# A change to a kernel

A Trainium2 kernel in raw Bass. Each change is traced through the code before it is run; then its result is given, and at the end why.

## The inputs

From the reference program:

~~~python
kernel_name = 'mk_macaron_d4_jaxref_r8_44bd70'
~~~

The reference program's inputs, by name, type and shape:

~~~text
L0_attn_x: float32 [4, 1024, 128]
L0_attn_w_qkv: float32 [384, 128]
L0_attn_b_qkv: float32 [384]
L0_attn_w_out: float32 [128, 128]
L0_attn_b_out: float32 [128]
L0_ffn_w1_w: float32 [512, 128]
L0_ffn_w1_s: float32 [512]
L0_ffn_w2_w: float32 [512, 128]
L0_ffn_w2_s: float32 [512]
L0_ffn_h1_w: float32 [512, 512]
L0_ffn_h1_s: float32 [512]
L0_ffn_h2_w: float32 [512, 512]
L0_ffn_h2_s: float32 [512]
L0_ffn_w3_w: float32 [128, 512]
L0_ffn_w3_s: float32 [128]
L1_attn_in_proj_w: float32 [512, 128]
L1_attn_conv_w: float32 [256, 1, 4]
L1_attn_conv_b: float32 [256]
L1_attn_x_proj_w: float32 [32, 256]
L1_attn_dt_proj_w: float32 [256, 256]
L1_attn_dt_proj_b: float32 [256]
L1_attn_out_proj_w: float32 [128, 256]
L1_attn_A_log: float32 [16]
L1_attn_D_param: float32 [256]
L1_ffn_gate_w: float32 [8, 128]
L1_ffn_gate_b: float32 [8]
L1_ffn_w1: float32 [8, 128, 128]
L1_ffn_b1: float32 [8, 128]
L1_ffn_w2: float32 [8, 128, 128]
L1_ffn_b2: float32 [8, 128]
L1_ffn_w3: float32 [8, 128, 128]
L1_ffn_b3: float32 [8, 128]
L2_attn_in_proj_w: float32 [256, 128]
L2_attn_conv_w: float32 [128, 2]
L2_attn_conv_b: float32 [128]
L2_attn_x_proj_w: float32 [96, 128]
L2_attn_dt_proj_w: float32 [128, 64]
L2_attn_dt_proj_b: float32 [128]
L2_attn_A_log: float32 [128, 16]
L2_attn_Dp: float32 [128]
L2_attn_out_proj_w: float32 [128, 128]
L2_attn_mnorm_g: float32 [128]
L2_attn_mnorm_b: float32 [128]
L2_attn_n1_g: float32 [128]
L2_attn_n1_b: float32 [128]
L2_attn_n2_g: float32 [128]
L2_attn_n2_b: float32 [128]
L2_attn_n3_g: float32 [128]
L2_attn_n3_b: float32 [128]
L2_attn_ffn_w1: float32 [512, 128]
L2_attn_ffn_w2: float32 [128, 512]
L2_attn_fe_w: float32 [128, 128]
L2_attn_fe_b: float32 [128]
L2_ffn_router_w: float32 [128, 8]
L2_ffn_w1: float32 [8, 128, 128]
L2_ffn_w2: float32 [8, 128, 128]
L2_ffn_shared_gate_up: float32 [128, 256]
L2_ffn_shared_down: float32 [128, 128]
L2_ffn_shared_gate_w: float32 [128, 1]
L3_attn_Wq: float32 [128, 128]
L3_attn_Wk: float32 [128, 128]
L3_attn_Wv: float32 [128, 128]
L3_attn_Wp: float32 [128, 128]
L3_attn_bp: float32 [128]
L3_attn_conv_w: float32 [128, 3]
L3_attn_conv_b: float32 [128]
L3_ffn_Wr: float32 [8, 128]
L3_ffn_br: float32 [8]
L3_ffn_W1: float32 [8, 512, 128]
L3_ffn_b1: float32 [8, 512]
L3_ffn_W2: float32 [8, 128, 512]
L3_ffn_b2: float32 [8, 128]
L3_ffn_gamma: float32 [128]
L3_ffn_beta: float32 [128]
~~~

## The kernel

This version passes the check below. Parts that the changes do not touch are left out, as marked.

~~~python
import concourse.bass as bass
from concourse import mybir
from collections import namedtuple
P = 128
T = 4096
NB, S = 4, 1024
C = 512
NC_ = T // C
TILE = 128
TPC = C // TILE
NH, HD = 16, 8
E8 = 8
# ... lines 13 to 59 left out
at_score at_exp at_pv at_acc
nat_in ones_set neg_exp neg_ready
gate_mm gate_step gate_pow gate_turn gate_out
gt_in0 gt_in1 gt_in2 gt_in3 gt_in4 gt_in5
native_in bias_mm bias_sum bias_turn bias_out gk_in0 gk_in1
m1_z1 m1_h1 m1_lo1 m1_z2 m1_wt m1_z3 m1_done
# ... lines 66 to 72 stand in the diff
Sems = namedtuple("Sems", SEMS)
Norm = namedtuple("Norm", "at key src ready pair dst free gain bias pace", defaults=(1.0,))
def weave(programs):
    parts = []
    for part in programs:
        at = next(part, None)
        if at is not None:
            parts.append([at, len(parts), part])
    while parts:
        first = min(parts)
        at = next(first[2], None)
        if at is None:
# ... lines 85 to 87 left out
def ring(uses, places):
    out, before = {}, {}
    for i, (_, key, release) in enumerate(sorted(uses, key=lambda u: u[0])):
        place = places[i % len(places)]
        out[key] = (place, before.get(place))
        before[place] = release
        out["end", place] = release
    return out
def build(nc, x_t, w0, w1, w2, w3, n0, n1, n2, n3, rw, cols, rows, mats, rope, zero, out):
    place = [nc.sbuf_base + 63 & ~63]
    def at(name, shape, dt, offset=None):
# ... lines 99 to 101 left out
        where = place[0] if offset is None else offset
        if offset is None:
# ... lines 104 to 124 left out
    ones = at("ones", [P, P], F32)
# ... lines 126 to 147 left out
    wa_t = at("mamba_tiles", [P, 32, C], F32, wa)
# ... lines 149 to 164 left out
    w1n = at("mamba1_weights", [P, N1_COLS], F32, nat)
# ... lines 166 to 168 left out
    psum = nc.alloc_psum_tensor("banks", [P, 8, C], F32)
# ... lines 170 to 181 left out
    def chunk(c):
        return X[:, c * C:(c + 1) * C]
# ... lines 184 to 191 left out
        eng.matmul(o, wh, hi, start=first, stop=False)
        eng.matmul(o, wl, hi, start=False, stop=False)
        return eng.matmul(o, wh, lo, start=False, stop=last)
    on_pe, on_act, on_dve, on_pool, on_sp = [], [], [], [], []
    x_ready = [lambda c=c: (x_in[c], 16) for c in range(NC_)]
    norms, xn_uses = [], []
# ... lines 198 to 207 left out
    def sp_setup(eng):
# ... lines 209 to 214 left out
        for c in range(NC_):
            yield 0.1 + (0 if c < 2 else 8 + c)
            eng.dma_start(chunk(c), x_t[:, c * C:(c + 1) * C]).then_inc(x_in[c], 16)
    def dve_setup(eng):
# ... lines 219 to 222 left out
        eng.memset(ones[:, :], 1.0).then_inc(s.const_ready)
# ... lines 224 to 256 left out
    def norm_banks():
        out, before = [], {}
# ... lines 259 to 279 left out
        for n, (m, (b, _)) in enumerate(zip(norms, norm_banks())):
# ... lines 281 to 301 left out
        for n, (m, (b, _)) in enumerate(zip(norms, norm_banks())):
# ... lines 303 to 313 left out
        for n, (m, (b, _)) in enumerate(zip(norms, norm_banks())):
# ... lines 315 to 321 left out
        for n, (m, (b, _)) in enumerate(zip(norms, norm_banks())):
# ... lines 323 to 338 left out
        for n, (m, (b, _)) in enumerate(zip(norms, norm_banks())):
# ... lines 340 to 363 left out
    def sp_stage(eng):
        for k, (when, before, dst, src) in enumerate(staged):
# ... lines 366 to 368 left out
            for sem, value in before():
                eng.wait_ge(sem, value)
            eng.dma_start(staging_tile(k, src)[1], src).then_inc(wl_in[k % 2], 16)
    def dve_stage(eng):
        for k, (when, before, dst, src) in enumerate(staged):
            yield when + 3.5
            eng.wait_ge(wl_in[k % 2], 16 * (k // 2 + 1))
            for sem, value in before():
# ... lines 377 to 391 left out
        x_ready[c] = lambda: (s.ffn_done, i + 1)
# ... lines 393 to 451 left out
    def act_ffn_ghi(eng):
        for i in range(len(ffn_b)):
            for f in range(4):
# ... lines 455 to 461 left out
                eng.activation(pair_a(f)[0], gate_tile(q), ACT.Copy).then_inc(s.ffn_ghi)
# ... lines 463 to 531 left out
    def dve_ffn_last(eng):
        for i in range(len(ffn_b)):
            yield ffn_last_at(i) + 3.0
            xs = chunk(i % NC_)
# ... lines 536 to 567 left out
    items = []
# ... lines 569 to 619 left out
    def pe_ring(eng):
        for n, (when, key) in enumerate(items):
# ... lines 622 to 624 left out
            bank = ring_bank(n)
            kind = key[0]
            if kind == "proj":
                _, b, half, side, table = key
# ... lines 629 to 634 left out
            elif kind == "v":
                _, b, half = key
# ... lines 637 to 639 left out
            elif kind == "search":
                _, g, m = key
# ... lines 642 to 655 left out
            elif kind == "out":
                _, b, half = key
                eng.wait_ge(s.ring_free, ring_no["num", b, half] + 1)
                z = eng.matmul(bank, w0n[:, N0["o"]:N0["o"] + P], fin, start=True, stop=True)
            else:
                _, b, half = key
# ... lines 662 to 666 left out
    def dve_ring(eng):
        for n, (when, key) in enumerate(items):
            yield when + 1.2
            eng.wait_ge(s.ring_pe, n + 1)
            bank = ring_bank(n)
            kind = key[0]
            if kind == "proj":
                _, b, half, side, table = key
# ... lines 675 to 681 left out
            elif kind == "v":
                _, b, half = key
# ... lines 684 to 693 left out
            elif kind == "search":
                _, g, m = key
# ... lines 696 to 704 left out
            elif kind == "turn":
                eng.tensor_scalar(low_of(key[1]), bank[0:32, 0:TILE], -1.0, None, ALU.mult).then_inc(s.ring_free)
            elif kind == "den":
                _, b, half = key
                if 2 * b + half:
                    eng.wait_ge(s.ring_pe, ring_no["out", (2 * b + half - 1) // 2, 1 - half] + 1)
                eng.reciprocal(fin, bank).then_inc(s.ring_free)
            elif kind == "num":
                eng.wait_ge(s.ring_free, n)
                eng.tensor_tensor(fin, bank, fin, ALU.mult).then_inc(s.ring_free)
            else:
                xs = chunk(2 * key[1] + key[2])
# ... lines 717 to 735 left out
    def act_turned(eng):
        for t, b, half, side, when in turns():
# ... lines 738 to 741 left out
            eng.activation(parts_t[:, t % 2, 0, :], turned(t, 0), ACT.Copy).then_inc(s.at_hi)
            yield when + 6.0
            eng.wait_ge(s.at_rest, t + 1)
            eng.activation(parts_t[:, t % 2, 1, :], turned(t, 1), ACT.Copy).then_inc(s.at_mid)
    def sp_turned(eng):
        for t, b, half, side, when in turns():
            yield when + 8.2
            eng.wait_ge(s.at_parts, t + 1)
            for part in range(3):
                eng.dma_start(parts_d[b, side, part, :, half * C:half * C + C],
                              parts_t[:, t % 2, part, :]).then_inc(part_out[t % 2], 16)
# ... lines 753 to 857 left out
        x_ready[c] = lambda c=c: (s.ring_free, ring_no["out", c // 2, c % 2] + 1)
# ... lines 859 to 902 left out
    def sp_native(eng):
# ... lines 904 to 906 left out
        eng.dma_start(w1n[:, :], n1).then_inc(s.nat_in, 16)
# ... lines 908 to 983 left out
    def dve_gates(eng):
        step, pows = 0, 0
        for n, (when, kind, key) in enumerate(gated):
# ... lines 987 to 996 left out
            if kind == "l2":
# ... lines 998 to 1000 left out
                eng.wait_ge(s.gate_step, step + 2)
# ... lines 1002 to 1005 left out
            else:
                eng.tensor_tensor(lg, both[:, :, E8:2 * E8], row("br1" if kind == "l1" else "br3"), ALU.add).then_inc(s.gate_step)
                yield at_ + 0.4
                eng.wait_ge(s.gate_step, step + 1)
# ... lines 1010 to 1012 left out
            if kind != "l3":
                yield at_ + 0.4
                eng.wait_ge(s.gate_step, step)
                eng.tensor_reduce(line(n, 0), lg, AX.X, ALU.max).then_inc(s.gate_step)
                yield at_ + 0.8
                eng.wait_ge(s.gate_step, step + 1)
                eng.tensor_tensor(grid(n, 1), lg, every(line(n, 0)), ALU.subtract).then_inc(s.gate_step)
                step, pows = step + 2, pows + (2 if kind == "l2" else 1)
# ... lines 1021 to 1024 left out
                eng.wait_ge(s.gate_step, step + 1)
                eng.reciprocal(line(n, 1), line(n, 1)).then_inc(s.gate_step)
                yield at_ + 4.4
                eng.wait_ge(s.gate_step, step + 2)
# ... lines 1029 to 1031 left out
            for k, g0 in ((0, 2), (1, 6)):
# ... lines 1033 to 1035 left out
                eng.wait_ge(s.gate_step, step)
                eng.tensor_reduce(line(n, 2 + k), src, AX.X, ALU.max).then_inc(s.gate_step)
                yield at_ + 0.8
                eng.wait_ge(s.gate_step, step + 1)
                eng.tensor_tensor(code, src, every(line(n, 2 + k)), ALU.is_equal).then_inc(s.gate_step)
                yield at_ + 1.2
                eng.wait_ge(s.gate_step, step + 2)
                eng.tensor_tensor(code, code, row("code"), ALU.mult).then_inc(s.gate_step)
                yield at_ + 1.6
                eng.wait_ge(s.gate_step, step + 3)
                eng.tensor_reduce(first, code, AX.X, ALU.max).then_inc(s.gate_step)
                yield at_ + 2.0
                eng.wait_ge(s.gate_step, step + 4)
                eng.tensor_tensor(mark, code, every(first), ALU.is_equal).then_inc(s.gate_step)
                step, at_ = step + 5, at_ + 2.0
                if k == 0:
                    yield at_ + 0.4
                    eng.wait_ge(s.gate_step, step)
                    eng.scalar_tensor_tensor(out=grid(n, 10), in0=mark, scalar=NEG, in1=lg, op0=ALU.mult,
                                             op1=ALU.add).then_inc(s.gate_step)
                    step, at_ = step + 1, at_ + 0.4
            yield at_ + 0.4
            eng.wait_ge(s.gate_step, step)
            if kind == "l1":
# ... lines 1060 to 1064 left out
                eng.wait_ge(s.gate_step, step + 2)
                eng.tensor_tensor(gate, one, two, ALU.add).then_inc(s.gate_step)
                step += 3
            elif kind == "l2":
                eng.tensor_tensor(one, one, two, ALU.add).then_inc(s.gate_step)
                yield at_ + 0.8
                eng.wait_ge(s.gate_step, step + 1)
# ... lines 1072 to 1075 left out
                eng.wait_ge(s.gate_step, step + 3)
                eng.reciprocal(gate[:, :, 8], line(n, 6)).then_inc(s.gate_step)
                step += 4
            else:
                eng.tensor_tensor(line(n, 5), line(n, 3), line(n, 2), ALU.subtract).then_inc(s.gate_step)
                step, pows = step + 1, pows + 1
# ... lines 1082 to 1085 left out
                eng.wait_ge(s.gate_step, step + 1)
                eng.reciprocal(line(n, 6), line(n, 6)).then_inc(s.gate_step)
                yield at_ + 3.2
                eng.wait_ge(s.gate_step, step + 2)
# ... lines 1090 to 1092 left out
                eng.wait_ge(s.gate_step, step + 3)
                eng.tensor_tensor(two, two, every(line(n, 5)), ALU.mult).then_inc(s.gate_step)
                yield at_ + 4.0
                eng.wait_ge(s.gate_step, step + 5)
# ... lines 1097 to 1111 left out
    on_pe.append(pe_gates)
    on_pool.append(pool_gates)
    on_dve.append(dve_gates)
# ... lines 1115 to 1126 left out
    def sp_spread(eng):
        for u, (when, key, e, _) in enumerate(spread):
# ... lines 1129 to 1137 left out
    def plan_moe(key, kind, c, begin, xp_release, keep=None):
        at_ = begin - 32.0
        norms.append(Norm(at_, key, lambda: chunk(c), x_ready[c], xp_release, None, None, None, None))
        if keep is not None:
            xn_uses.append((at_, key, keep))
# ... lines 1143 to 1150 left out
    M1_US, M1_CHUNK = 2.7, 23.0
    m1_at = []
    def plan_moe1(begin):
        for c in range(NC_):
            cc = len(m1_at)
            m1_at.append(begin + M1_CHUNK * c)
            plan_moe(("m1", cc), "l1", c, m1_at[cc], lambda cc=cc: (s.m1_z1, E8 * (cc + 1)))
            for e in range(E8):
                u = E8 * cc + e
                assert len(spread) == m1_u(u)
                spread.append((m1_at[cc] + M1_US * e + 7.2, ("m1", cc), e, (s.m1_z3, u + 1)))
            x_ready[c] = lambda cc=cc: (s.m1_done, cc + 1)
    def m1_items(after):
        for cc, begin in enumerate(m1_at):
            for e in range(E8):
                yield E8 * cc + e, cc, e, begin + M1_US * e + after
    def sp_m1_rows(eng):
        for cc, begin in enumerate(m1_at):
            yield begin - 1.7
            n = gate_no["m1", cc]
# ... lines 1171 to 1175 left out
            eng.dma_start(gk_of(cc), gates_d[n, 0:E8 * C].rearrange("(e k) -> e k", k=C)).then_inc((s.gk_in0, s.gk_in1)[cc % 2], 16)
    def pe_m1_first(eng):
        for k, cc, e, when in m1_items(0.0):
            yield when
            if e == 0:
                eng.wait_ge(*paired(("m1", cc)))
# ... lines 1182 to 1188 stand in the diff
            split_mm(eng, psum[:, 2 + k % 2, :], parts(w1r, 2 * e * P), hi, lo, True, True).then_inc(s.m1_z1)
    def act_m1_first(eng):
        for k, cc, e, when in m1_items(1.2):
            yield when
            eng.wait_ge(s.m1_z1, k + 1)
            if k == 0:
# ... lines 1195 to 1199 left out
            eng.activation(h1_of(k), psum[:, 2 + k % 2, :], ACT.Relu, bias=col("l1b1", e)).then_inc(s.m1_h1)
    def dve_m1_first(eng):
        for k, cc, e, when in m1_items(3.0):
            yield when
            eng.wait_ge(s.m1_h1, k + 1)
            hi, lo = p1_of(k)
            eng.tensor_tensor(lo, h1_of(k), hi.bitcast(F32), ALU.subtract).then_inc(s.m1_lo1)
    def pe_m1_second(eng):
        for k, cc, e, when in m1_items(5.4):
            yield when
# ... lines 1210 to 1218 stand in the diff
            hi, lo = p1_of(k)
            split_mm(eng, psum[:, 4 + k % 2, :], parts(w1r, (2 * e + 1) * P), hi, lo, True, True).then_inc(s.m1_z2)
    def dve_m1_weighed(eng):
        for k, cc, e, when in m1_items(6.8):
            yield when
            if k == 0:
# ... lines 1225 to 1228 left out
            eng.scalar_tensor_tensor(out=gt_of(u), in0=psum[:, 4 + k % 2, :], scalar=bias1[:, 1, e:e + 1], in1=gt_of(u),
                                     op0=ALU.max, op1=ALU.mult).then_inc(s.m1_wt)
    def pe_m1_third(eng):
        for k, cc, e, when in m1_items(9.6):
            yield when
            if e == 0:
                if k == 0:
                    eng.wait_ge(s.ffn_done, 2 * NC_)
# ... lines 1237 to 1243 stand in the diff
            eng.matmul(psum[:, 6, :], w1k[:, e, :], gt_of(m1_u(k)), start=False, stop=e == E8 - 1).then_inc(s.m1_z3)
    def dve_m1_x(eng):
        for cc, begin in enumerate(m1_at):
            yield begin + M1_US * (E8 - 1) + 11.0
            xs = chunk(cc % NC_)
            eng.wait_ge(s.m1_z3, E8 * (cc + 1))
            eng.tensor_tensor(xs, psum[:, 6, :], xs, ALU.add).then_inc(s.m1_done)
    on_sp += [sp_m1_rows]
    on_pe += [pe_m1_first, pe_m1_second, pe_m1_third]
    on_act += [act_m1_first]
# ... lines 1254 to 1261 stand in the diff
    MA_PE = numbered("in0 in1 gate0 gate1 dt0 dt1 bc bs bg out")
# ... lines 1263 to 1313 stand in the diff
        for i in range(NC_):
# ... lines 1315 to 1324 stand in the diff
                count += 1
                for d in range(1, 4):
                    w = col("m1conv", 2 * (3 - d) + blk)
                    eng.wait_ge(s.ma_conv, count)
                    whole = eng.scalar_tensor_tensor(out=t[:, d:C], in0=v[:, 0:C - d], scalar=w, in1=t[:, d:C], op0=ALU.mult,
                                                     op1=ALU.add)
                    if c % 2:
                        head = eng.scalar_tensor_tensor(out=t[:, 0:d], in0=tails[:, c - 1, blk, 3 - d:3], scalar=w,
                                                        in1=t[:, 0:d], op0=ALU.mult, op1=ALU.add)
                    else:
                        head = whole
                    if d < 3:
                        head.then_inc(s.ma_conv)
                        count += 1
                    else:
                        head.then_inc(ma_dve(i, f"conv{blk}")[0])
    def pe_ma_back(eng):
# ... lines 1342 to 1444 stand in the diff
        for c in range(NC_):
            cc = len(m2_at)
            m2_at.append(begin + M2_CHUNK * c)
            plan_moe(("m2", cc), "l2", c, m2_at[cc], lambda cc=cc: (s.m2_z1, 10 * (cc + 1)))
            for e in range(9):
# ... lines 1450 to 1452 left out
            x_ready[c] = lambda cc=cc: (s.m2_done, cc + 1)
    def m2_items(after, shared=0.0):
        for cc, begin in enumerate(m2_at):
            for e in range(9):
                yield 9 * cc + e, cc, e, begin + M2_US * e + after + (shared if e == 8 else 0.0)
    def pe_m2_first(eng):
        for k, cc, e, when in m2_items(0.0):
# ... lines 1460 to 1465 left out
            if z < 2:
                eng.wait_ge(s.m1_h1, 127 + z)
            elif k == 72:
                eng.wait_ge(s.m2_h, 72)
                eng.wait_ge(*mb_dve(7, "yd"))
            elif k == 73:
                eng.wait_ge(s.m2_up, 8)
                eng.wait_ge(s.st_h, NS * NC_)
            elif e == 1:
                eng.wait_ge(s.m2_up, cc)
            elif e == 0:
# ... lines 1477 to 1508 left out
    def pe_m2_second(eng):
        for k, cc, e, when in m2_items(5.0, 1.0):
            yield when
            if e == 0:
                if cc:
                    eng.wait_ge(s.m2_done, cc)
                else:
                    eng.wait_ge(s.m1_wt, 127)
# ... lines 1517 to 1522 left out
    def dve_m2_x(eng):
        for cc, begin in enumerate(m2_at):
            yield begin + M2_US * 8 + 7.6
            xs = chunk(cc % NC_)
            eng.wait_ge(s.m2_z2, 9 * (cc + 1))
            eng.tensor_tensor(xs, psum[:, 4, :], xs, ALU.add).then_inc(s.m2_done)
    on_pe += [pe_m2_first, pe_m2_second]
    on_act += [act_m2_first]
    on_dve += [dve_m2_weighed, dve_m2_x]
    plan_moe2(m1_at[-1] + M1_CHUNK + 9.0)
    LANES = 4
# ... lines 1534 to 1537 left out
    MB_PE = numbered("x z d bc dt out f0 f1 f2 f3 g fe")
    MB_ACT = numbered("tail silu sz d b0 abs b1 exp ln b2 oc l0 l1 l2 l3")
    MB_DVE = numbered("conv r0 m r1 dl u yd yz addm k0 k1 k2 k3 addf fb x")
    def mb_pe(i, name):
        return (s.mb_pe0, s.mb_pe1, s.mb_pe2, s.mb_pe3)[i % LANES], len(MB_PE) * (i // LANES) + MB_PE[name]
    def mb_act(i, name):
        return (s.mb_act0, s.mb_act1, s.mb_act2, s.mb_act3)[i % LANES], len(MB_ACT) * (i // LANES) + MB_ACT[name]
    def mb_dve(i, name):
        return (s.mb_dve0, s.mb_dve1, s.mb_dve2, s.mb_dve3)[i % LANES], len(MB_DVE) * (i // LANES) + MB_DVE[name]
    def lane_tile(i, n):
        return wa_t[:, 3 * n + i % LANES, :] if i % LANES < 3 else main[:, n, :]
# ... lines 1549 to 1554 left out
    def dl_of(i):
        return wa_t[:, 9 + i % 2, :]
    def u_of(i):
        return wa_t[:, 11 + i % 2, :]
    def bc_of(i):
        return wa_t[:, 13 + i % 2, :].bitcast(BF16)[:, 0:C]
    rest_t, d64 = wa_t[:, 15, :], wa_t[0:64, 16, :]
    def da_of(q):
        return wa_t[:, 17 + q % 6, :]
    def cc_of(q):
        return wa_t[:, 23 + q % 4, :]
    def zb_of(q):
        return psum[:, 7 if q % 2 else 3, :]
    def hid_of(o):
        return wa_t[:, 27 + o, :]
    MISC = (("x", 30.0, "dve", "conv"), ("z", 31.5, "act", "sz"), ("d", 39.0, "act", "d"), ("bc", 42.5, "dve", "r0"),
# ... lines 1571 to 1573 left out
    for i in range(NC_):
        for name, after, who, step in MISC:
            misc.append((mb_at[i] + after, (i, name),
                         (lambda i=i, step=step: mb_dve(i, step)) if who == "dve" else (lambda i=i, step=step: mb_act(i, step))))
    misc_at = ring(misc, (5, 6))
    def mb_misc_end(bank):
        return misc_at["end", bank]()
    def misc_bank(i, name):
        return psum[:, misc_at[i, name][0], :]
    for i, c in enumerate(ACROSS):
        t0 = mb_at[i]
        norms.append(Norm(t0, ("s", i), lambda c=c: chunk(c), x_ready[c], None, lambda i=i: src_of(i),
                          (lambda i=i: mb_dve(i - LANES, "x")) if i >= LANES else (lambda: ma_dve(7, "x")), None, None, PACE))
        norms.append(Norm(t0 + 14.0, ("h", i), lambda i=i: src_of(i), lambda i=i: normed(("s", i)), None, None, None,
                          col("n1g"), col("n1b"), PACE))
        xn_uses.append((t0 + 14.0, ("h", i), lambda i=i: mb_pe(i, "z")))
        norms.append(Norm(t0 + 133.5, ("m", i), lambda i=i: sz_of(i), lambda i=i: mb_act(i, "oc"), None, None, None,
                          col("mg"), col("mb"), PACE))
        xn_uses.append((t0 + 133.5, ("m", i), lambda i=i: mb_dve(i, "addm")))
        norms.append(Norm(t0 + 152.0, ("f", i), lambda i=i: src_of(i), lambda i=i: mb_dve(i, "addm"), None, None, None,
                          col("n2g"), col("n2b"), PACE))
        xn_uses.append((t0 + 152.0, ("f", i), lambda i=i: mb_pe(i, "f3")))
        norms.append(Norm(t0 + 205.0, ("e", i), lambda i=i: src_of(i), lambda i=i: mb_dve(i, "addf"), None, None, None,
                          col("n3g"), col("n3b"), PACE))
        xn_uses.append((t0 + 205.0, ("e", i), lambda i=i: mb_pe(i, "fe")))
        x_ready[c] = lambda i=i: mb_dve(i, "x")
    def mb_lanes(part):
        return [lambda eng, lane=lane: part(eng, range(lane, NC_, LANES)) for lane in range(LANES)]
    def pe_mb(eng, chunks):
        for i in chunks:
            for name, after, _, _ in MISC:
                yield mb_at[i] + after
                bank = misc_bank(i, name)
                free = misc_at[i, name][1]
                if free is not None:
                    eng.wait_ge(*free())
                elif misc_at[i, name][0] == 5:
                    eng.wait_ge(s.m1_wt, 128)
                else:
                    eng.wait_ge(s.m1_done, 16)
                if name == "x":
                    eng.wait_ge(*normed(("h", i)))
                    z = eng.matmul(bank, w2n[:, 0:P], xn(("h", i)), start=True, stop=True)
                elif name == "z":
                    z = eng.matmul(bank, w2n[:, P:2 * P], xn(("h", i)), start=True, stop=True)
                elif name == "d":
                    eng.wait_ge(*mb_act(i, "silu"))
                    z = eng.matmul(bank[0:64, :], w2n[:, N2["xdt"]:N2["xdt"] + 64], xc_of(i), start=True, stop=True)
                elif name == "bc":
                    z = eng.matmul(bank[0:96, :], w2n[:, N2["xbc"]:N2["xbc"] + 96], xc_of(i), start=True, stop=True)
                elif name == "dt":
                    eng.wait_ge(*mb_act(i, "d"))
                    z = eng.matmul(bank, w2n[0:64, N2["dt"]:N2["dt"] + P], d64, start=True, stop=True)
                elif name == "out":
                    eng.wait_ge(*mb_dve(i, "yz"))
                    z = eng.matmul(bank, w2n[:, N2["o"]:N2["o"] + P], xc_of(i), start=True, stop=True)
                elif name == "g":
                    eng.wait_ge(*mb_dve(i, "k3"))
                    for o in range(4):
                        w = N2["f2"] + o * P
                        z = eng.matmul(bank, w2n[:, w:w + P], hid_of(o), start=o == 0, stop=o == 3)
                elif name == "fe":
                    eng.wait_ge(*normed(("e", i)))
                    z = eng.matmul(bank, w2n[:, N2["fe"]:N2["fe"] + P], xn(("e", i)), start=True, stop=True)
                else:
# ... lines 1639 to 1641 left out
                    z = eng.matmul(bank, w2n[:, w:w + P], xn(("f", i)), start=True, stop=True)
                z.then_inc(mb_pe(i, name)[0])
    def act_mb(eng, chunks):
        for i in chunks:
# ... lines 1646 to 1649 left out
            eng.activation(tails[:, c, 0, 3:4], misc_bank(i, "x")[:, C - 1:C], ACT.Copy).then_inc(sem)
# ... lines 1651 to 1655 left out
            if i >= LANES:
                eng.wait_ge(*mb_dve(i - LANES, "x"))
# ... lines 1658 to 1662 left out
            eng.activation(d64, misc_bank(i, "d")[0:64, :], ACT.Copy).then_inc(sem)
            yield t0 + 45.0
            eng.wait_ge(*mb_pe(i, "bc"))
            if i >= 2:
                eng.wait_ge(s.st_zc, NS * (i - 1))
            eng.activation(bcb[0:96, :], misc_bank(i, "bc")[0:96, :], ACT.Copy).then_inc(sem)
# ... lines 1669 to 1675 left out
            eng.activation(bcb[32:64, :], rest_t[32:64, :], ACT.Copy)
            eng.activation(bcb[64:96, :], rest_t[64:96, :], ACT.Copy).then_inc(sem)
# ... lines 1678 to 1685 left out
            eng.activation(bcb[64:96, :], rest_t[64:96, :], ACT.Copy).then_inc(sem)
            yield t0 + 132.0
            eng.wait_ge(*mb_pe(i, "out"))
            eng.activation(sz_of(i), misc_bank(i, "out"), ACT.Copy).then_inc(sem)
            for o in range(4):
# ... lines 1691 to 1694 left out
                eng.activation(hid_of(o), misc_bank(i, f"f{o}"), ACT.Copy, scale=0.01).then_inc(sem)
    def dve_mb(eng, chunks):
        for i in chunks:
# ... lines 1698 to 1702 left out
            if i >= LANES:
                eng.wait_ge(*mb_pe(i - LANES, "out"))
# ... lines 1705 to 1708 left out
            if c % 2:
                eng.wait_ge(*mb_act(ACROSS.index(c - 1), "tail"))
# ... lines 1711 to 1717 left out
            eng.tensor_tensor(rest_t[0:96, :], misc_bank(i, "bc")[0:96, :], bcb[0:96, :], ALU.subtract).then_inc(sem)
# ... lines 1719 to 1755 left out
            eng.tensor_tensor(chunk(c), chunk(c), src, ALU.add).then_inc(sem)
    def state_items(after):
        for i in range(NC_):
            for n in range(NS):
                yield NS * i + n, i, n, mb_at[i] + STATES_AT + STATE_US * n + after
    M2_FIRST_GATES = 2 * NC_ * GATE_STEPS["l1"] + NC_ * GATE_STEPS["l2"]
    def act_state_da(eng):
# ... lines 1763 to 1771 left out
    def pe_state_zb(eng):
        for q, i, n, when in state_items(-1.6):
# ... lines 1774 to 1776 left out
            elif q == 1:
# ... lines 1778 to 1784 left out
    def dve_state_db(eng):
# ... lines 1786 to 1791 left out
    def dve_state_scan(eng):
        for q, i, n, when in state_items(1.4):
# ... lines 1794 to 1797 left out
            if c % 2:
                eng.wait_ge(s.st_keep, NS * ACROSS.index(c - 1) + n + 1)
# ... lines 1800 to 1807 left out
    def pe_state_zc(eng):
# ... lines 1809 to 1816 left out
    def act_state_cc(eng):
        for q, i, n, when in state_items(1.8):
# ... lines 1819 to 1822 left out
            eng.activation(cc_of(q), psum[:, 4, :], ACT.Copy).then_inc(s.st_cc)
# ... lines 1824 to 1829 left out
    def pe_state_sum(eng):
        for q, i, n, when in state_items(6.4):
            yield when
            if n == 0:
                if i:
                    eng.wait_ge(*mb_dve(i - 1, "yd"))
                else:
                    eng.wait_ge(s.m2_h, 72)
            eng.wait_ge(s.st_y, q + 1)
            eng.matmul(psum[:, 2, :], ident, cc_of(q), start=n == 0, stop=n == NS - 1).then_inc(s.st_acc)
    on_pe += [*mb_lanes(pe_mb), pe_state_zb, pe_state_zc, pe_state_sum]
    on_act += [*mb_lanes(act_mb), act_state_da, act_state_cc]
    on_dve += [*mb_lanes(dve_mb), dve_state_db, dve_state_scan]
    on_pool += [pool_state_keep, pool_state_y]
    plan_moe2(mb_at[-1] + 150.0)
    M3_US, M3_CHUNK = 1.4, 47.0
    m3_at = []
    w3_base = len(staged)
    for e in range(E8):
        stage_weights(m2_at[NC_] + 84.0 + 10.0 * e, 5.0, lambda: (mb_dve(7, "x"),),
                      in_pieces(w3r[:, e, :, :], w3[e], L3W_COLS))
    def plan_moe3(begin):
        for c in range(NC_):
# ... lines 1853 to 1860 left out
            norms.append(Norm(t0 + 54.0, ("y", cc), lambda cc=cc: xn(("m3", cc)),
                              lambda cc=cc: (s.moe_add, E8 * (cc + 1)), None, lambda cc=cc: xn(("m3", cc)), None,
                              col("l3g"), col("l3be")))
            x_ready[c] = lambda cc=cc: (s.m3_done, cc + 1)
    def m3_blocks(after):
        for cc, begin in enumerate(m3_at):
            for e in range(E8):
                for f in range(4):
                    j = 4 * (E8 * cc + e) + f
                    yield j, cc, e, f, begin + M3_US * (4 * e + f) + after
# ... lines 1871 to 1874 left out
    def pe_m3_first(eng):
        for j, cc, e, f, when in m3_blocks(0.0):
# ... lines 1877 to 1883 left out
            elif j == 1:
# ... lines 1885 to 1910 left out
    def pe_m3_second(eng):
        for j, cc, e, f, when in m3_blocks(4.2):
# ... lines 1913 to 1916 left out
            elif f == 0 and k == 1:
                eng.wait_ge(*mb_misc_end(5))
            elif f == 0:
# ... lines 1920 to 1944 left out
    def dve_m3_x(eng):
        for cc, begin in enumerate(m3_at):
            yield begin + 54.0 + NORM_US
            xs = chunk(cc % NC_)
# ... lines 1949 to 2036 left out
    def act_la(eng):
        for b in range(NB):
            t0 = la_at[b]
            for half in range(2):
# ... lines 2041 to 2046 left out
                eng.activation(v, psum[:, 3, :], ACT.Copy).then_inc(s.la_act)
# ... lines 2048 to 2050 left out
    def dve_la(eng):
        for b in range(NB):
# ... lines 2053 to 2088 left out
            for half in range(2):
# ... lines 2090 to 2096 left out
                if half:
                    yield t0 + 30.0
                    eng.wait_ge(*la_pe(b, "p0"))
                    xs = chunk(2 * b)
# ... lines 2101 to 2108 left out
            xs = chunk(2 * b + 1)
# ... lines 2110 to 2115 left out
    norms.sort(key=lambda m: m.at)
# ... lines 2117 to 2120 left out
    xp_at.update(ring([(m.at, m.key, m.pair) for m in pairs], range(2)))
    def sp_out(eng):
        yield 1e6
        for c in range(NC_):
            eng.wait_ge(*x_ready[c]())
            eng.dma_start(out[:, c * C:(c + 1) * C], chunk(c)).then_inc(s.out_done, 16)
        eng.wait_ge(s.out_done, 16 * NC_)
    on_sp.append(sp_out)
    with nc.Block() as block:
        @block.sync
        def _(eng):
            weave([part(eng) for part in on_sp])
        @block.tensor
        def _(eng):
            weave([part(eng) for part in on_pe])
        @block.scalar
        def _(eng):
            weave([part(eng) for part in on_act])
        @block.vector
        def _(eng):
            weave([part(eng) for part in on_dve])
        @block.gpsimd
        def _(eng):
# ... lines 2144 to 2218 left out
~~~

## The check

Each version is built for the chip and then run in the instruction-level simulator with its race detector on. The run must end, and the outputs must be finite and agree with the reference within bounds. A version can fail by a data race, a semaphore race, a deadlock, NaN or inf, wrong values, a read of memory that it has not written, or a refusal by the build. The simulator fills memory that was never written with NaN and refuses most reads of bytes that still belong to an earlier tile.

## Change 1, to the kernel above

~~~diff
--- before.py
+++ after.py
@@ -66,7 +66,7 @@
 m2_z1 m2_h m2_up m2_wt m2_z2 m2_done
 m3_z1 m3_h m3_lo m3_z2 m3_done
 moe_wt moe_add
-ma_conv ma_pe0 ma_pe1 ma_pe2 ma_act0 ma_act1 ma_act2 ma_dve0 ma_dve1 ma_dve2
+ma_conv ma_pe0 ma_pe1 ma_pe2 ma_pe3 ma_act0 ma_act1 ma_act2 ma_act3 ma_dve0 ma_dve1 ma_dve2 ma_dve3
 mb_conv mb_pe0 mb_pe1 mb_pe2 mb_pe3 mb_act0 mb_act1 mb_act2 mb_act3 mb_dve0 mb_dve1 mb_dve2 mb_dve3
 st_da st_zb st_db st_h st_keep st_zc st_cc st_y st_acc
 la_pe la_act la_dve""".split()
@@ -1182,7 +1182,9 @@
             if k == 0:
                 eng.wait_ge(s.wl_lo, w1_count)
             if k == 64:
-                eng.wait_ge(*ma_act(7, "sz1"))
+                eng.wait_ge(*ma_dve(7, "gm"))
+            if k == 65:
+                eng.wait_ge(*ma_act(7, "g"))
             if k >= 2:
                 eng.wait_ge(s.m1_h1, k - 1)
             hi, lo = pair_of(("m1", cc))
@@ -1210,9 +1212,9 @@
             if k == 0:
                 eng.wait_ge(s.ffn_g, 8 * NC_)
             if k == 64:
-                eng.wait_ge(*ma_dve(7, "gm"))
+                eng.wait_ge(*ma_dve(7, "m0"))
             if k == 65:
-                eng.wait_ge(*ma_act(7, "g"))
+                eng.wait_ge(*ma_dve(7, "x"))
             if k >= 2:
                 eng.wait_ge(s.m1_wt, k - 1)
             eng.wait_ge(s.m1_lo1, k + 1)
@@ -1237,7 +1239,7 @@
                 else:
                     eng.wait_ge(s.m1_done, cc)
                 if k == 64:
-                    eng.wait_ge(*ma_dve(7, "x"))
+                    eng.wait_ge(*ma_dve(7, "ct"))
                 eng.wait_ge((s.gk_in0, s.gk_in1)[cc % 2], 16 * (cc // 2 + 1))
                 eng.matmul(psum[:, 6, :], bias1_rows[:, :], gk_of(cc), start=True, stop=False)
             eng.wait_ge(s.m1_wt, k + 1)
@@ -1254,8 +1256,8 @@
     on_dve += [dve_m1_first, dve_m1_weighed, dve_m1_x]
     plan_moe1(T_B + 4.0)
     ACROSS = (0, 2, 4, 6, 1, 3, 5, 7)
-    MA_US = 25.0
-    T_MA = m1_at[-1] + M1_CHUNK + 2.0
+    MA_US, MA_LANES = 21.0, 4
+    T_MA = m1_at[-1] + 21.0
     ma_at = [T_MA + MA_US * i for i in range(NC_)]
     def numbered(names):
         return {name: n + 1 for n, name in enumerate(names.split())}
@@ -1263,51 +1265,58 @@
     MA_ACT = numbered("tail0 tail1 silu0 sz0 silu1 sz1 abs0 abs1 exp0 exp1 ln0 ln1 bt g")
     MA_DVE = numbered("conv0 conv1 m0 m1 m0a dt0 m1a dt1 ct gm y0a y0 y1a y1 x")
     def ma_pe(i, name):
-        return (s.ma_pe0, s.ma_pe1, s.ma_pe2)[i % 3], len(MA_PE) * (i // 3) + MA_PE[name]
+        return (s.ma_pe0, s.ma_pe1, s.ma_pe2, s.ma_pe3)[i % MA_LANES], len(MA_PE) * (i // MA_LANES) + MA_PE[name]
     def ma_act(i, name):
-        return (s.ma_act0, s.ma_act1, s.ma_act2)[i % 3], len(MA_ACT) * (i // 3) + MA_ACT[name]
+        return (s.ma_act0, s.ma_act1, s.ma_act2, s.ma_act3)[i % MA_LANES], len(MA_ACT) * (i // MA_LANES) + MA_ACT[name]
     def ma_dve(i, name):
-        return (s.ma_dve0, s.ma_dve1, s.ma_dve2)[i % 3], len(MA_DVE) * (i // 3) + MA_DVE[name]
+        return (s.ma_dve0, s.ma_dve1, s.ma_dve2, s.ma_dve3)[i % MA_LANES], len(MA_DVE) * (i // MA_LANES) + MA_DVE[name]
     for i, c in enumerate(ACROSS):
-        norms.append(Norm(ma_at[i] - 14.0, ("ma", i), lambda c=c: chunk(c), x_ready[c], None, None, None, None, None))
-        xn_uses.append((ma_at[i] - 14.0, ("ma", i), lambda i=i: ma_pe(i, "gate1")))
+        norms.append(Norm(ma_at[i] - 15.0, ("ma", i), lambda c=c: chunk(c), x_ready[c], None, None, None, None, None, 1.25))
+        xn_uses.append((ma_at[i] - 15.0, ("ma", i), lambda i=i: ma_pe(i, "gate1")))
         x_ready[c] = lambda i=i: ma_dve(i, "x")
     def ma_tile(i, name):
-        return wa_t[:, 8 * (i % 3) + ("xc0", "xc1", "sz0", "sz1", "a0", "m0", "a1", "m1").index(name), :]
+        return wa_t[:, 8 * (i % MA_LANES) + ("xc0", "xc1", "sz0", "sz1", "a0", "m0", "a1", "m1").index(name), :]
+    MA_BANKS = {2: (("in0", 0.0, "dve", "conv0"), ("gate0", 6.8, "act", "sz0"), ("bs", 31.0, "dve", "gm")),
+                3: (("in1", 1.0, "dve", "conv1"), ("gate1", 10.2, "act", "sz1"), ("bg", 35.0, "act", "g")),
+                4: (("dt0", 13.2, "dve", "m0"),), 5: (("dt1", 15.2, "dve", "m1"), ("out", 46.5, "dve", "x")),
+                6: (("bc", 17.5, "dve", "ct"),)}
+    MA_STEP = {name: (bank, after) for bank, uses in MA_BANKS.items() for name, after, _, _ in uses}
+    ma_bank = {}
+    for bank, uses in MA_BANKS.items():
+        ma_bank.update(ring([(ma_at[i] + after, (i, name), (ma_dve if who == "dve" else ma_act)(i, step))
+                             for i in range(NC_) for name, after, who, step in uses], (bank,)))
+    def ma_bank_free(i, name):
+        before = ma_bank[i, name][1]
+        return {2: (s.m1_h1, 64), 3: (s.m1_h1, 64), 4: (s.m1_wt, 64), 5: (s.m1_wt, 64),
+                6: (s.m1_done, 8)}[MA_STEP[name][0]] if before is None else before
     def pe_ma_front(eng):
         for i in range(NC_):
-            for step, name, bank in ((0.0, "in0", 2), (1.1, "in1", 3), (5.5, "gate0", 2), (9.0, "gate1", 3)):
-                yield ma_at[i] + step
+            for name in ("in0", "in1", "gate0", "gate1"):
+                bank, after = MA_STEP[name]
+                yield ma_at[i] + after
                 if name == "in0":
                     if i == 0:
                         eng.wait_ge(s.nat_in, 48)
-                        eng.wait_ge(s.m1_h1, 64)
-                    else:
-                        eng.wait_ge(*ma_act(i - 1, "sz0"))
                     eng.wait_ge(*normed(("ma", i)))
-                elif name == "in1":
-                    if i:
-                        eng.wait_ge(*ma_act(i - 1, "sz1"))
-                else:
-                    eng.wait_ge(*ma_dve(i, "conv0" if name == "gate0" else "conv1"))
+                eng.wait_ge(*ma_bank_free(i, name))
                 w = N1["in"] + {"in0": 0, "in1": 1, "gate0": 2, "gate1": 3}[name] * P
                 eng.matmul(psum[:, bank, :], w1n[:, w:w + P], xn(("ma", i)), start=True, stop=True).then_inc(ma_pe(i, name)[0])
     def act_ma_front(eng):
         for i in range(NC_):
             for blk in range(2):
-                yield ma_at[i] + 1.6 + 1.1 * blk
+                yield ma_at[i] + 1.9 + 1.1 * blk
                 eng.wait_ge(*ma_pe(i, f"in{blk}"))
                 eng.activation(tails[:, ACROSS[i], blk, 0:3], psum[:, 2 + blk, C - 3:C],
                                ACT.Copy).then_inc(ma_act(i, f"tail{blk}")[0])
             for blk in range(2):
                 t, z = ma_tile(i, f"xc{blk}"), ma_tile(i, f"sz{blk}")
-                yield ma_at[i] + 5.4 + 3.4 * blk
+                yield ma_at[i] + 6.6 + 3.4 * blk
                 eng.wait_ge(*ma_dve(i, f"conv{blk}"))
                 eng.activation(t, t, ACT.Silu, bias=col("m1cb", blk)).then_inc(ma_act(i, f"silu{blk}")[0])
-                yield ma_at[i] + 6.9 + 3.4 * blk
+                yield ma_at[i] + 8.8 + 3.4 * blk
                 eng.wait_ge(*ma_pe(i, f"gate{blk}"))
-                if i >= 3:
-                    eng.wait_ge(*ma_dve(i - 3, "x"))
+                if i >= MA_LANES:
+                    eng.wait_ge(*ma_dve(i - MA_LANES, "x"))
                 eng.activation(z, psum[:, 2 + blk, :], ACT.Silu).then_inc(ma_act(i, f"sz{blk}")[0])
     def dve_ma_conv(eng):
         count = 0
@@ -1315,10 +1324,10 @@
             c = ACROSS[i]
             for blk in range(2):
                 t, v = ma_tile(i, f"xc{blk}"), psum[:, 2 + blk, :]
-                yield ma_at[i] + 2.2 + 3.3 * blk
+                yield ma_at[i] + 2.6 + 3.4 * blk
                 eng.wait_ge(*ma_act(i, f"tail{blk}"))
-                if i >= 3:
-                    eng.wait_ge(*ma_pe(i - 3, "out"))
+                if i >= MA_LANES:
+                    eng.wait_ge(*ma_pe(i - MA_LANES, "out"))
                 if c % 2 and blk == 0:
                     eng.wait_ge(*ma_act(ACROSS.index(c - 1), "tail1"))
                 eng.tensor_scalar(t, v, col("m1conv", 6 + blk), None, ALU.mult).then_inc(s.ma_conv)
@@ -1342,103 +1351,100 @@
         for i in range(NC_):
             xc0, xc1 = ma_tile(i, "xc0"), ma_tile(i, "xc1")
             for o in range(2):
-                yield ma_at[i] + 10.5 + 2.1 * o
-                if i == 0:
-                    eng.wait_ge(s.m1_wt, 64)
-                else:
-                    eng.wait_ge(*(ma_dve(i - 1, "gm") if o == 0 else ma_act(i - 1, "g")))
+                yield ma_at[i] + MA_STEP[f"dt{o}"][1]
+                eng.wait_ge(*ma_bank_free(i, f"dt{o}"))
                 eng.wait_ge(*ma_act(i, "silu1"))
                 for k, x in enumerate((xc0, xc1)):
                     w = N1["dt"] + k * 2 * P + o * P
                     z = eng.matmul(psum[:, 4 + o, :], w1n[:, w:w + P], x, start=k == 0, stop=k == 1)
                 z.then_inc(ma_pe(i, f"dt{o}")[0])
-            yield ma_at[i] + 14.7
-            if i == 0:
-                eng.wait_ge(s.m1_done, 8)
-            else:
-                eng.wait_ge(*ma_dve(i - 1, "x"))
+            yield ma_at[i] + MA_STEP["bc"][1]
+            eng.wait_ge(*ma_bank_free(i, "bc"))
             for k, x in enumerate((xc0, xc1)):
                 for half in range(2):
                     w = N1["x"] + k * 32 + half * 16
                     z = eng.matmul(psum[32 * half:32 * half + 16, 6, :], w1n[:, w:w + 16], x, start=k == 0, stop=k == 1,
                                    tile_position=(0, 32 * half))
             z.then_inc(ma_pe(i, "bc")[0])
-            yield ma_at[i] + 21.6
+            yield ma_at[i] + MA_STEP["bs"][1]
+            eng.wait_ge(*ma_bank_free(i, "bs"))
             eng.wait_ge(*ma_dve(i, "dt1"))
-            eng.matmul(psum[:, 4, :], ones[:, :], ma_tile(i, "m0"), start=True, stop=False)
-            eng.matmul(psum[:, 4, :], ones[:, :], ma_tile(i, "m1"), start=False, stop=True).then_inc(ma_pe(i, "bs")[0])
-            yield ma_at[i] + 23.8
+            eng.matmul(psum[:, 2, :], ones[:, :], ma_tile(i, "m0"), start=True, stop=False)
+            eng.matmul(psum[:, 2, :], ones[:, :], ma_tile(i, "m1"), start=False, stop=True).then_inc(ma_pe(i, "bs")[0])
+            yield ma_at[i] + MA_STEP["bg"][1]
+            eng.wait_ge(*ma_bank_free(i, "bg"))
             eng.wait_ge(*ma_dve(i, "ct"))
-            eng.matmul(psum[:, 5, :], ones[0:16, :], ma_tile(i, "a1")[0:16, :], start=True, stop=True).then_inc(ma_pe(i, "bg")[0])
-            yield ma_at[i] + 30.0
+            eng.matmul(psum[:, 3, :], ones[0:16, :], ma_tile(i, "a1")[0:16, :], start=True, stop=True).then_inc(ma_pe(i, "bg")[0])
+            yield ma_at[i] + MA_STEP["out"][1]
+            eng.wait_ge(*ma_bank_free(i, "out"))
             eng.wait_ge(*ma_dve(i, "y1"))
             for k, x in enumerate((xc0, xc1)):
                 w = N1["o"] + k * P
-                z = eng.matmul(psum[:, 6, :], w1n[:, w:w + P], x, start=k == 0, stop=k == 1)
+                z = eng.matmul(psum[:, 5, :], w1n[:, w:w + P], x, start=k == 0, stop=k == 1)
             z.then_inc(ma_pe(i, "out")[0])
     def act_ma_back(eng):
         for i in range(NC_):
             a0, a1 = ma_tile(i, "a0"), ma_tile(i, "a1")
-            yield ma_at[i] + 12.8
+            yield ma_at[i] + 16.0
             eng.wait_ge(*ma_pe(i, "dt0"))
             eng.activation(a0, psum[:, 4, :], ACT.Abs, bias=col("m1dtb", 0)).then_inc(ma_act(i, "abs0")[0])
-            yield ma_at[i] + 14.9
+            yield ma_at[i] + 18.2
             eng.wait_ge(*ma_pe(i, "dt1"))
             eng.activation(a1, psum[:, 5, :], ACT.Abs, bias=col("m1dtb", 1)).then_inc(ma_act(i, "abs1")[0])
             for o, a in enumerate((a0, a1)):
-                yield ma_at[i] + 15.6 + 0.7 * o
+                yield ma_at[i] + 20.5 + 0.8 * o
                 eng.wait_ge(*ma_dve(i, f"m{o}"))
                 eng.activation(a, a, ACT.Exp, scale=-1.0).then_inc(ma_act(i, f"exp{o}")[0])
             for o, a in enumerate((a0, a1)):
-                yield ma_at[i] + 17.0 + 0.7 * o
+                yield ma_at[i] + 23.0 + 0.8 * o
                 eng.wait_ge(*ma_act(i, f"exp{o}"))
                 eng.activation(a, a, ACT.Ln, bias=1.0).then_inc(ma_act(i, f"ln{o}")[0])
-            yield ma_at[i] + 19.0
+            yield ma_at[i] + 29.0
             eng.wait_ge(*ma_pe(i, "bc"))
             eng.wait_ge(*ma_dve(i, "m0a"))
             eng.activation(a0[0:16, :], psum[0:16, 6, :], ACT.Copy).then_inc(ma_act(i, "bt")[0])
-            yield ma_at[i] + 25.0
+            yield ma_at[i] + 37.2
             eng.wait_ge(*ma_pe(i, "bg"))
-            eng.activation(a0, psum[:, 5, :], ACT.Copy).then_inc(ma_act(i, "g")[0])
+            eng.activation(a0, psum[:, 3, :], ACT.Copy).then_inc(ma_act(i, "g")[0])
     def dve_ma_back(eng):
         for i in range(NC_):
             a, m = (ma_tile(i, "a0"), ma_tile(i, "a1")), (ma_tile(i, "m0"), ma_tile(i, "m1"))
             xc, sz = (ma_tile(i, "xc0"), ma_tile(i, "xc1")), (ma_tile(i, "sz0"), ma_tile(i, "sz1"))
             for o in range(2):
-                yield ma_at[i] + 13.7 + 2.1 * o
+                yield ma_at[i] + 17.5 + 2.3 * o
                 eng.wait_ge(*ma_act(i, f"abs{o}"))
                 eng.tensor_scalar(m[o], psum[:, 4 + o, :], col("m1dtb", o), 0.0, ALU.add, ALU.max).then_inc(ma_dve(i, f"m{o}")[0])
             for o in range(2):
-                yield ma_at[i] + 18.0 + 1.6 * o
+                yield ma_at[i] + 25.5 + 1.8 * o
                 eng.wait_ge(*ma_act(i, f"ln{o}"))
                 eng.tensor_tensor(m[o], a[o], m[o], ALU.add).then_inc(ma_dve(i, f"m{o}a")[0])
-                yield ma_at[i] + 18.8 + 1.6 * o
+                yield ma_at[i] + 26.4 + 1.8 * o
                 eng.wait_ge(*ma_dve(i, f"m{o}a"))
                 eng.tensor_tensor(m[o], m[o], xc[o], ALU.mult).then_inc(ma_dve(i, f"dt{o}")[0])
-            yield ma_at[i] + 21.2
+            yield ma_at[i] + 31.5
             eng.wait_ge(*ma_act(i, "bt"))
             eng.tensor_tensor(a[1][0:16, :], psum[32:48, 6, :], a[0][0:16, :], ALU.mult).then_inc(ma_dve(i, "ct")[0])
             g = a[0]
-            yield ma_at[i] + 25.9
+            yield ma_at[i] + 39.0
             eng.wait_ge(*ma_act(i, "g"))
             eng.wait_ge(*ma_pe(i, "bs"))
-            eng.tensor_tensor(g, psum[:, 4, :], g, ALU.mult).then_inc(ma_dve(i, "gm")[0])
+            eng.tensor_tensor(g, psum[:, 2, :], g, ALU.mult).then_inc(ma_dve(i, "gm")[0])
             for k in range(2):
-                yield ma_at[i] + 26.7 + 1.6 * k
+                yield ma_at[i] + 40.3 + 2.2 * k
                 eng.wait_ge(*ma_dve(i, "gm"))
                 eng.scalar_tensor_tensor(out=xc[k], in0=xc[k], scalar=col("m1D", k), in1=g, op0=ALU.mult,
                                          op1=ALU.add).then_inc(ma_dve(i, f"y{k}a")[0])
-                yield ma_at[i] + 27.5 + 1.6 * k
+                yield ma_at[i] + 41.4 + 2.2 * k
                 eng.wait_ge(*ma_dve(i, f"y{k}a"))
                 eng.tensor_tensor(xc[k], xc[k], sz[k], ALU.mult).then_inc(ma_dve(i, f"y{k}")[0])
-            yield ma_at[i] + 32.4
+            yield ma_at[i] + 49.5
             xs = chunk(ACROSS[i])
             eng.wait_ge(*ma_pe(i, "out"))
-            eng.tensor_tensor(xs, psum[:, 6, :], xs, ALU.add).then_inc(ma_dve(i, "x")[0])
+            eng.tensor_tensor(xs, psum[:, 5, :], xs, ALU.add).then_inc(ma_dve(i, "x")[0])
     on_pe += [pe_ma_front, pe_ma_back]
     on_act += [act_ma_front, act_ma_back]
     on_dve += [dve_ma_conv, dve_ma_back]
-    plan_moe1(ma_at[-1] + 21.5)
+    plan_moe1(ma_at[-1] + 44.0)
     M2_US, M2_CHUNK = 2.1, 20.0
     m2_at = []
     def plan_moe2(begin):
~~~

### Trace

1. Hunks in order.
 - SEMS: adds ma_pe3, ma_act3, ma_dve3.
 - pe_m1_first: k=64 now waits gm(7) for bank 2, and k=65 waits act g(7) for bank 3.
 - pe_m1_second: k=64 waits m0(7) for bank 4, and k=65 waits x(7) for bank 5.
 - pe_m1_third: k=64 waits ct(7) for bank 6.
 - Timing: MA_US goes from 25.0 to 21.0, lanes from 3 to 4, and T_MA is 4 earlier.
 - ma_pe, ma_act, ma_dve and ma_tile use i % 4. wa_t slots run 0..31 instead of 0..23. The norms get pace 1.25.
 - New MA_BANKS, MA_STEP, ma_bank and ma_bank_free: bank waits come from `ring`.
 - pe_ma_front, act_ma_front, dve_ma_conv: bank waits from the ring, offsets and reuse distance changed.
 - pe_ma_back, act_ma_back, dve_ma_back: bs moves to bank 2, bg to bank 3, out to bank 5; times are stretched.
 - plan_moe1 begins at ma_at[-1] + 44.0.

2. Names and counts. MA_DVE gives conv0=1, conv1=2, m0=3, m1=4, m0a=5, dt0=6, m1a=7, dt1=8, ct=9, gm=10, y0a=11, y0=12, y1a=13, y1=14, x=15. The order in which the DVE code increments for one i is the same. Each lane semaphore serves i and i+4. ma_tile's largest index is 8*3+7 = 31, inside `[P, 32, C]`. The Norm call passes ten values for ten fields. These close by count.

3. m1's second pass. The last use of bank 2 is bs(7), released by gm(7). Bank 3 ends with bg(7), released by act g(7); bank 4 with dt0(7), released by m0(7); bank 5 with out(7), released by x(7); bank 6 with bc(7), released by ct(7). The five new waits name exactly these. m0 comes after abs0 by `eng.wait_ge(*ma_act(i, f"abs{o}"))`, so both readers of bank 4 are covered. ct comes after bt by its wait on `ma_act(i, "bt")`, which covers bank 6.

4. Ring for bank 2, with times relative to T_MA: in0(0) 0, gate0(0) 6.8, in0(1) 21, gate0(1) 27.8, bs(0) 31, in0(2) 42, gate0(2) 48.8, bs(1) 52, in0(3) 63. Hence bs(0) waits act sz0(1), and in0(2) waits gm(0). Does the PE issue in that order? pe_ma_front yields 21 and 27.8 before pe_ma_back yields 31, so gate0(1) stands ahead of bs(0) on the queue. sz0(1) needs that gate and ACT work at 29.8; act_ma_back's bt(0) at 29.0 does not depend on bs(0). No cycle appears here.

5. Ring for bank 3: in1(0) 1, gate1(0) 10.2, in1(1) 22, gate1(1) 31.2, bg(0) 35, in1(2) 43. bg(0) waits sz1(1). Its ACT entry is at 21+8.8+3.4 = 33.2, ahead of g(0) at 37.2, so ACT is not stuck behind g(0). This holds.

6. Ring for bank 5, with uses dt1 at +15.2 and out at +46.5: dt1(0) 15.2, dt1(1) 36.2, out(0) 46.5, dt1(2) 57.2, out(1) 67.5, dt1(3) 78.2, out(2) 88.5. At the tail come dt1(7) 162.2, out(6) 172.5, out(7) 193.5. `ring` sets `out[key] = (place, before.get(place))` over the sorted times. The waits become: dt1(0) has none and takes (m1_wt, 64); dt1(1) waits m1(0); out(0) waits m1(1), which is (ma_dve1, 4); dt1(2) waits x(0).

7. Is dt1(1) really issued before out(0)? Both are emitted by the one generator pe_ma_back. Its loop `for i in range(NC_)` runs dt0, dt1, bc, bs, bg and out of i, and only then goes on to i+1. It is registered once, `on_pe += [pe_ma_front, pe_ma_back]`, not once per lane as `mb_lanes` does. After the yield at 46.5 it emits out(0), and only afterwards yields ma_at[1]+13.2 = 34.2. `weave` interleaves different generators; part of its body is left out, but it cannot draw a later instruction from a generator before the earlier one has been emitted. The PE queue therefore holds out(0) first, then dt0(1), then dt1(1).

8. Following the wait: before out(0) the PE executes `eng.wait_ge(*ma_bank_free(i, "out"))`, that is ma_dve1 >= 4. Incrementers of ma_dve1 are i=1 and i=5 only. For i=1, conv0 and conv1 bring it to 2. m0(1) waits act abs0(1), which waits `ma_pe(i, "dt0")` for i=1. That increment is attached to dt0(1), behind out(0) on the same PE queue. The value stays at 2. The blocked wait holds the PE sequencer, and the skill page on PSUM says that matmuls start and complete in program order, so dt0(1) cannot overtake.

9. Could i=5 supply the count? Its in0 is at 105 on the same blocked PE queue, and its conv needs in0(5). It cannot.

10. The DVE side has the same shape. dve_ma_back emits x(0), which waits out(0), before m0(1). Even if the PE were free to issue dt0(1), m0(1) would sit behind x(0), and x(0) needs out(0), which needs m1(1). This is a second closed cycle through the same ring edge.

11. Does anything in the old form avoid this? There out came at +30.0 and x at +32.4, while dt0 of the next chunk stood at 25+10.5 = 35.5, so serial emission agreed with the times. With MA_US 21 and out at 46.5 the passes overlap, and a loop serial in i no longer matches the sorted order.

12. Remaining places. Banks 4 and 6 have one use per chunk: dt0(i+1) waits m0(i), and bc(i+1) waits ct(i), each earlier in serial order. Slots 24..31 of wa_t are first written by conv(3) at 65.6, after DVE has stopped at x(0) (49.5). Who else used those bytes stands in lines left out. Bank entry at the start is guarded by (m1_h1, 64), (m1_wt, 64) and (m1_done, 8), the same values as before, so no earlier PSUM race shows. Three more semaphores are a small growth; the total is not printed.

13. Weighing. The cycle out(0) → m1(1) → abs1(1) and m0(1) → dt matmuls of i=1 → behind out(0) exists on every schedule, in the first Mamba chunk. Nothing printed fails before it: banks 2, 3, 4 and 6 close, and the slots newly in use are not reached. The forecast is that the run stops with PE waiting on ma_dve1 >= 4 while it stands at 2.

Verdict before the run: it deadlocks (chance of passing: 2 in 100).

### Result

The version deadlocked.

~~~text
DeadlockException: Deadlock detected!
simulate(): machine quiescent with 29 timeline(s) still parked — deadlock:
  core 0 I-1020: parked on SemWait { wait: SyncWait { sync_type: semaphore, id: 164, ant_name: Some("gate_step"), wait_mode: sem_ge_imm, wait_value: Some(198), wait_reg: None }, receive_overhead_ns: 0 }
  core 0 I-11176: parked on SemWait { wait: SyncWait { sync_type: semaphore, id: 211, ant_name: Some("ma_dve1"), wait_mode: sem_ge_imm, wait_value: Some(4), wait_reg: None }, receive_overhead_ns: 12 }
  core 0 I-23612: parked on SemWait { wait: SyncWait { sync_type: semaphore, id: 203, ant_name: Some("ma_pe1"), wait_mode: sem_ge_imm, wait_value: Some(5), wait_reg: None }, receive_overhead_ns: 8 }
  core 0 I-32368: parked on SemWait { wait: SyncWait { sync_type: semaphore, id: 208, ant_name: Some("ma_act2"), wait_mode: sem_ge_imm, wait_value: Some(1), wait_reg: None }, receive_overhead_ns: 7 }
[cut]
~~~

## Trying a fix

Steps 7 to 10 found it: PE is parked on ma_dve1 >= 4, out(0)'s wait for m1(1), because `pe_ma_back` emits all of chunk 0 first. The printed message is cut. The repair must make emission follow the ring's times on PE, ACT and DVE; one back generator per lane does so and keeps the overlap.

~~~diff
--- before.py
+++ after.py
@@ -1348,6 +1348,8 @@
                     else:
                         head.then_inc(ma_dve(i, f"conv{blk}")[0])
-    def pe_ma_back(eng):
-        for i in range(NC_):
+    def ma_lanes(part):
+        return [lambda eng, lane=lane: part(eng, range(lane, NC_, MA_LANES)) for lane in range(MA_LANES)]
+    def pe_ma_back(eng, chunks):
+        for i in chunks:
             xc0, xc1 = ma_tile(i, "xc0"), ma_tile(i, "xc1")
             for o in range(2):
@@ -1383,6 +1385,6 @@
                 z = eng.matmul(psum[:, 5, :], w1n[:, w:w + P], x, start=k == 0, stop=k == 1)
             z.then_inc(ma_pe(i, "out")[0])
-    def act_ma_back(eng):
-        for i in range(NC_):
+    def act_ma_back(eng, chunks):
+        for i in chunks:
             a0, a1 = ma_tile(i, "a0"), ma_tile(i, "a1")
             yield ma_at[i] + 16.0
@@ -1407,6 +1409,6 @@
             eng.wait_ge(*ma_pe(i, "bg"))
             eng.activation(a0, psum[:, 3, :], ACT.Copy).then_inc(ma_act(i, "g")[0])
-    def dve_ma_back(eng):
-        for i in range(NC_):
+    def dve_ma_back(eng, chunks):
+        for i in chunks:
             a, m = (ma_tile(i, "a0"), ma_tile(i, "a1")), (ma_tile(i, "m0"), ma_tile(i, "m1"))
             xc, sz = (ma_tile(i, "xc0"), ma_tile(i, "xc1")), (ma_tile(i, "sz0"), ma_tile(i, "sz1"))
@@ -1442,7 +1444,7 @@
             eng.wait_ge(*ma_pe(i, "out"))
             eng.tensor_tensor(xs, psum[:, 5, :], xs, ALU.add).then_inc(ma_dve(i, "x")[0])
-    on_pe += [pe_ma_front, pe_ma_back]
-    on_act += [act_ma_front, act_ma_back]
-    on_dve += [dve_ma_conv, dve_ma_back]
+    on_pe += [pe_ma_front, *ma_lanes(pe_ma_back)]
+    on_act += [act_ma_front, *ma_lanes(act_ma_back)]
+    on_dve += [dve_ma_conv, *ma_lanes(dve_ma_back)]
     plan_moe1(ma_at[-1] + 44.0)
     M2_US, M2_CHUNK = 2.1, 20.0
~~~

dt1(1) at 36.2 and m1(1) at 40.8 now precede out(0) at 46.5, and x(0) at 49.5 precedes dt1(2) at 57.2. The other printed bank waits also point backward in time, and chunks of one lane start 84 apart, past 49.5, so the counts keep their order. The risks, both hidden by the deadlock, are the earlier users of slots 24 to 31 and the norm's pace of 1.25, which rest on left-out lines. The closed arithmetic outweighs them. Chance of passing: 77 in 100.

The patched version passed the check.

The pass confirms the cure, and no overlap or part of the change is given up; the patched version was not run on a chip. "on PE, ACT and DVE" asks too much: the serial ACT code only puts g(0), 37.2, ahead of abs0(1), 37.0, and g(0) needs nothing from chunk 1's back part. "both hidden by the deadlock" is too wide: ACT had reached abs0(1), behind tail0(1), which needs in0(1), so the norms of chunks 0 and 1 had already run at pace 1.25 before the stop; only some later norms and the slots were hidden. No run tested a hunk alone. The slots and the pace rested on left-out lines; the simulator raised nothing there.

## Why change 1 failed

The rule comes from the code: a bank's ring order must agree with the order in which one queue receives its instructions. Before the change, hand-written bank waits reached back only to chunk i-1, which suited a serial loop.

A chip would hang too (not run). The wait stands on PE's own instruction stream, the Trainium skill has MATMULs run in program order, and its hang page names unsatisfiable semaphore waits as a cause.

The trace in hindsight. The verdict was right. Steps 6 to 8 decided it.

Step 12 is false in "after DVE has stopped at x(0) (49.5)". ACT is held at abs0(1), so tail0(2), planned at 43.9, never runs, and DVE stops at the conv of i=2, planned at 44.6; the printed wait `ma_act2` >= 1 fits this.

Step 10's DVE cycle is real in the code but was not reached; the patched version lanes `dve_ma_back` and lacks it. Steps 7 and 12 touched left-out lines. The pass settles, for the simulator only, the doubt over slots 24 to 31.

To carry over. When a time-sorted ring chooses the waits for a shared bank and passes begin to overlap, compare the sorted order with the order in which each generator emits its instructions; a loop serial in `i` cannot issue the next chunk's early step ahead of this chunk's late one.
